# A change to a kernel

A Trainium2 kernel in Tile for eight cores. Each change is traced through the code before it is run; then its result is given, and at the end why.

## The reference

~~~python
import numpy as np
import jax
import jax.numpy as jnp
def _softmax(x, axis=-1):
    return jax.nn.softmax(x, axis=axis)
def _gelu(x):
    return jax.nn.gelu(x, approximate=True)
def _silu(x):
    return jax.nn.silu(x)
def _sigmoid(x):
    return jax.nn.sigmoid(x)
def _layernorm(x, axis=-1, eps=1e-05):
    m = jnp.mean(x, axis=axis, keepdims=True)
    v = jnp.var(x, axis=axis, keepdims=True)
    return (x - m) / jnp.sqrt(v + eps)
def _scatter_add(tgt, idx, src, axis=0):
    return tgt.at[idx].add(src)
def _segment_sum(src, seg, n):
    return jax.ops.segment_sum(src, seg, n)
kernel_name = 'mk_macaron_d1_jaxref_r4_bfa9d4'
def setup_float32(seed: int=0):
    np.random.seed(seed)
    _w = jnp.asarray
    def _L0_attn_setup():
        import math
        import jax, jax.numpy as jnp
        import numpy as np
        A = 256
        H = 16
        HS = A // H
        M = 64
        ITERS = 6
        def split_heads(t):
            B, L, _ = t.shape
            return t.reshape(B, L, H, HS).transpose(0, 2, 1, 3)
        def moore_penrose_pinv(x, num_iter):
            abs_x = jnp.abs(x)
            col = abs_x.sum(axis=-1).max(axis=-1)
            row = abs_x.sum(axis=-2).max(axis=-1)
            z = jnp.swapaxes(x, -1, -2) / (col * row)[..., None, None]
            I = jnp.eye(x.shape[-1], dtype=x.dtype)
            for _ in range(num_iter):
                xz = x @ z
                z = 0.25 * z @ (13.0 * I - xz @ (15.0 * I - xz @ (7.0 * I - xz)))
            return z
        key = jax.random.key(0)
        ks = jax.random.split(key, 6)
        x = jax.random.normal(ks[0], (4, 1024, A), dtype=jnp.float32)
        s = 1.0 / math.sqrt(A)
        Wk = jax.random.normal(ks[1], (A, A), dtype=jnp.float32) * s
        Wq = jax.random.normal(ks[2], (A, A), dtype=jnp.float32) * s
        Wv = jax.random.normal(ks[3], (A, A), dtype=jnp.float32) * s
        Wo = jax.random.normal(ks[4], (A, A), dtype=jnp.float32) * s
        bo = jnp.zeros((A,), dtype=jnp.float32)
        return {'x': x, 'Wk': Wk, 'Wq': Wq, 'Wv': Wv, 'Wo': Wo, 'bo': bo}
    _L0_attn_in = _L0_attn_setup()
    def _L0_ffn_setup():
        import jax, jax.numpy as jnp
        import numpy as np
        B, S, H, F, E = (1, 512, 256, 512, 8)
        def _swiglu(x, wg, wu, wd):
            return jax.nn.silu(x @ wg.T) * (x @ wu.T) @ wd.T
        key = jax.random.key(0)
        ks = jax.random.split(key, 8)
        sc = 1.0 / np.sqrt(H)
        scf = 1.0 / np.sqrt(F)
        return {'hidden_states': jax.random.normal(ks[0], (B, S, H), jnp.float32), 'gate_w': jax.random.normal(ks[1], (E, H), jnp.float32) * sc, 'shared_gate': jax.random.normal(ks[2], (F, H), jnp.float32) * sc, 'shared_up': jax.random.normal(ks[3], (F, H), jnp.float32) * sc, 'shared_down': jax.random.normal(ks[4], (H, F), jnp.float32) * scf, 'r_gate': jax.random.normal(ks[5], (E, F, H), jnp.float32) * sc, 'r_up': jax.random.normal(ks[6], (E, F, H), jnp.float32) * sc, 'r_down': jax.random.normal(ks[7], (E, H, F), jnp.float32) * scf}
    _L0_ffn_in = _L0_ffn_setup()
    _d = {'L0_attn_x': _L0_attn_in['x'], 'L0_attn_Wk': _L0_attn_in['Wk'], 'L0_attn_Wq': _L0_attn_in['Wq'], 'L0_attn_Wv': _L0_attn_in['Wv'], 'L0_attn_Wo': _L0_attn_in['Wo'], 'L0_attn_bo': _L0_attn_in['bo'], 'L0_ffn_gate_w': _L0_ffn_in['gate_w'], 'L0_ffn_shared_gate': _L0_ffn_in['shared_gate'], 'L0_ffn_shared_up': _L0_ffn_in['shared_up'], 'L0_ffn_shared_down': _L0_ffn_in['shared_down'], 'L0_ffn_r_gate': _L0_ffn_in['r_gate'], 'L0_ffn_r_up': _L0_ffn_in['r_up'], 'L0_ffn_r_down': _L0_ffn_in['r_down']}
    _x0 = _d['L0_attn_x']
    _d['L0_attn_x'] = jax.random.normal(jax.random.fold_in(jax.random.key(0), 1), (8, 512, 256), dtype=_x0.dtype)
    del _x0
    return _d
def reference_float32(L0_attn_x, L0_attn_Wk, L0_attn_Wq, L0_attn_Wv, L0_attn_Wo, L0_attn_bo, L0_ffn_gate_w, L0_ffn_shared_gate, L0_ffn_shared_up, L0_ffn_shared_down, L0_ffn_r_gate, L0_ffn_r_up, L0_ffn_r_down):
    def _L0_attn_ref(x, Wk, Wq, Wv, Wo, bo):
        import math
        import jax, jax.numpy as jnp
        import numpy as np
        A = 256
        H = 16
        HS = A // H
        M = 64
        ITERS = 6
        def split_heads(t):
            B, L, _ = t.shape
            return t.reshape(B, L, H, HS).transpose(0, 2, 1, 3)
        def moore_penrose_pinv(x, num_iter):
            abs_x = jnp.abs(x)
            col = abs_x.sum(axis=-1).max(axis=-1)
            row = abs_x.sum(axis=-2).max(axis=-1)
            z = jnp.swapaxes(x, -1, -2) / (col * row)[..., None, None]
            I = jnp.eye(x.shape[-1], dtype=x.dtype)
            for _ in range(num_iter):
                xz = x @ z
                z = 0.25 * z @ (13.0 * I - xz @ (15.0 * I - xz @ (7.0 * I - xz)))
            return z
        B, L, _ = x.shape
        k = split_heads(x @ Wk)
        q = split_heads(x @ Wq)
        v = split_heads(x @ Wv)
        q = q / math.sqrt(HS)
        denom = L // M
        q_l = q.reshape(B, H, M, denom, HS).sum(axis=-2) / denom
        k_l = k.reshape(B, H, M, denom, HS).sum(axis=-2) / denom
        s1 = jax.nn.softmax(jnp.einsum('bhld,bhmd->bhlm', q, k_l), axis=-1)
        s2 = jax.nn.softmax(jnp.einsum('bhmd,bhnd->bhmn', q_l, k_l), axis=-1)
        s3 = jax.nn.softmax(jnp.einsum('bhmd,bhld->bhml', q_l, k), axis=-1)
        z_star = moore_penrose_pinv(s2, ITERS)
        out = s1 @ (z_star @ (s3 @ v))
        out = out.transpose(0, 2, 1, 3).reshape(B, L, A)
        return out @ Wo + bo
    def _L0_ffn_ref(hidden_states, gate_w, shared_gate, shared_up, shared_down, r_gate, r_up, r_down):
        import jax, jax.numpy as jnp
        import numpy as np
        B, S, H, F, E = (1, 512, 256, 512, 8)
        def _swiglu(x, wg, wu, wd):
            return jax.nn.silu(x @ wg.T) * (x @ wu.T) @ wd.T
        b, s, h = hidden_states.shape
        x = hidden_states.reshape(-1, h)
        shared_out = _swiglu(x, shared_gate, shared_up, shared_down)
        logits = x @ gate_w.T
        top_id = jnp.argmax(logits, axis=-1)
        score = jax.nn.sigmoid(jnp.max(logits, axis=-1))
        xs = x * score[:, None]
        def body(acc, ws):
            wg, wu, wd, e = ws
            xe = jnp.where((top_id == e)[:, None], xs, 0.0)
            return (acc + _swiglu(xe, wg, wu, wd), None)
        acc0 = jnp.zeros_like(x)
        routed_out, _ = jax.lax.scan(body, acc0, (r_gate, r_up, r_down, jnp.arange(E)))
        return (shared_out + routed_out).reshape(b, s, h)
    x = L0_attn_x
    x = x + 0.5 * _L0_ffn_ref(_layernorm(x, axis=-1), L0_ffn_gate_w, L0_ffn_shared_gate, L0_ffn_shared_up, L0_ffn_shared_down, L0_ffn_r_gate, L0_ffn_r_up, L0_ffn_r_down)
    x = x + _L0_attn_ref(_layernorm(x, axis=-1), L0_attn_Wk, L0_attn_Wq, L0_attn_Wv, L0_attn_Wo, L0_attn_bo)
    x = x + 0.5 * _L0_ffn_ref(_layernorm(x, axis=-1), L0_ffn_gate_w, L0_ffn_shared_gate, L0_ffn_shared_up, L0_ffn_shared_down, L0_ffn_r_gate, L0_ffn_r_up, L0_ffn_r_down)
    return x
_drawn_inputs = setup_float32
def setup_float32(seed=0):
    import zlib
    import numpy as np
    out = dict(_drawn_inputs(seed))
    spreads = {'L0_attn_bo': (0.0, 0.1)}
    factors = {}
    for name, (base, spread) in spreads.items():
        noise = np.random.default_rng([zlib.crc32(name.encode()), seed]).standard_normal(out[name].shape)
        drawn = base * np.exp(spread * noise) if base else spread * noise
        out[name] = jnp.asarray(drawn.astype(out[name].dtype))
    for name, factor in factors.items():
        out[name] = (out[name] * factor).astype(out[name].dtype)
    return out
def setup_inputs():
    return {k: jnp.asarray(v).astype(jnp.bfloat16) for k, v in setup_float32(0).items()}
def reference(**inputs):
    out = reference_float32(**{k: v.astype(jnp.float32) for k, v in inputs.items()})
    return jax.tree.map(lambda v: v.astype(jnp.bfloat16), out)
~~~

## The kernel

This version passes the check below. Parts that the changes do not touch are left out, as marked.

~~~python
import concourse.bass as bass
import concourse.tile as tile
from concourse import mybir
from concourse.replica_groups import CoreAddress, get_dma_mask_from_physical, logical_to_physical_core_id
BF = mybir.dt.bfloat16
F16 = mybir.dt.float16
F32 = mybir.dt.float32
ALU = mybir.AluOpType
ACTF = mybir.ActivationFunctionType
AX = mybir.AxisListType
ALL = ("core_a", "core_b", "hbm")
def input_shard_spec():
# ... lines 13 to 18 left out
def A(t):
    return t[tuple(slice(None) for _ in t.shape)]
def bc(ap, dim, n):
    shape = list(ap.shape)
    shape[dim] = n
    return ap.broadcast_to(shape)
class K:
    def __init__(self, tc, ins, outs):
# ... lines 27 to 33 stand in the diff
        nc = self.nc
        sb = self.sb
        import numpy as np
        import ml_dtypes
        p = np.arange(128)
        cols = {}
# ... lines 40 to 47 stand in the diff
        ind[row == 0, :64] = -1.0
        ind[row == 1, 64:] = -1.0
        cols["ind"] = ind
        cols["pool16"] = (p[:, None] // 8 == np.arange(16)[None]) * 0.125
        half = (p[:, None] // 64 == np.arange(2)[None]).astype(float)
        cols["bones"] = np.repeat(half, 64, axis=1)
        cols["b32"] = np.repeat(half, 16, axis=1)
        def table(cols, npdt, dt, nm, eng):
            data = np.concatenate(list(cols.values()), axis=1).astype(npdt)
            t = sb([data.shape[0], data.shape[1]], dt, nm)
            eng.dma_start(out=t[:], in_=A(nc.inline_tensor(data, name="tab_" + nm)))
            o = 0
            for k, v in cols.items():
                setattr(self, k, t[:, o:o + v.shape[1]])
                o += v.shape[1]
        table({"idb": cols.pop("idb")}, ml_dtypes.bfloat16, BF, "cid", nc.sync)
        def later():
            fc = {}
            fc["sid"] = p[:, None] + 128.0 * np.arange(8)[None]
            fc["rev8"] = np.tile(8.0 - np.arange(8)[None], (128, 4))
            fc["mask2"] = (p[:, None] % 32 // 16 == np.arange(2)[None]).astype(float)
            fc["hm"] = half
# ... lines 70 to 77 stand in the diff
            table(hc, np.float16, F16, "cf16", nc.sync)
        self.eps = sb([128, 1], F32, "eps")
        nc.vector.memset(self.eps[:], 1e-5)
        self.ones = sb([128, 128], BF, "ones")
        nc.vector.memset(self.ones[:], 1.0)
        self.nones = sb([128, 128], BF, "nones")
# ... lines 84 to 87 left out
    def copy(self, eng, out, in_):
        if eng == "a":
            self.nc.scalar.copy(out, in_)
        else:
            self.nc.vector.tensor_copy(out, in_)
    def wpiece(self, pieces, out, nat, tag="ps"):
        nc = self.nc
        for i0 in range(0, len(pieces), 4):
            part = pieces[i0:i0 + 4]
            n = len(part) * 128
            pt = self.ps([128, n], BF, tag)
            for i, (m, a, j) in enumerate(part):
                nc.tensor.transpose(pt[:, i * 128:(i + 1) * 128], nat[m][:, a, j * 128:(j + 1) * 128], self.idb[:])
            self.copy("da"[i0 // 4 % 2], out[:, i0 * 128:i0 * 128 + n], pt[:])
    def layernorm(self, x, nm, engs):
# ... lines 103 to 112 left out
        nc.scalar.activation(ln[:], mv[:, :, 1], ACTF.Ln, bias=self.eps[:])
        nc.scalar.activation(rs[:], ln[:], ACTF.Exp, scale=-0.5)
        if "a" in engs:
            nc.vector.scalar_tensor_tensor(nmr[:], mv[:, :, 0], -1.0, rs[:], ALU.mult, ALU.mult)
        hi = self.sb([128, 4, 256], BF, nm + "hi")
        for c in range(4):
            if engs[c] == "a":
                nc.scalar.activation(hi[:, c, :], x[c], ACTF.Identity, scale=rs[:, c:c + 1], bias=nmr[:, c:c + 1])
            else:
                nc.vector.tensor_scalar(hi[:, c, :], x[c], mv[:, c, 0:1], rs[:, c:c + 1], ALU.subtract, ALU.mult)
        return hi, rs
    def split(self, src, nm, shape, tags=(None, None)):
        hi, lo = self.sb(shape, BF, nm + "_h", tag=tags[0]), self.sb(shape, BF, nm + "_l", tag=tags[1])
        self.nc.vector.tensor_copy(A(hi), src)
        self.nc.vector.tensor_tensor(A(lo), src, A(hi), ALU.subtract)
        return hi, lo
    def gate_weights(self, gw):
        nc, sb = self.nc, self.sb
        sm = sb([8, 1], F32, "gsm")
        nc.vector.reduce_sum(sm[:], gw[:], AX.X)
        nc.vector.tensor_scalar(sm[:], sm[:], 1.0 / 256, None, ALU.mult)
        gc = sb([8, 256], F32, "gc")
        nc.vector.tensor_scalar(gc[:], gw[:], sm[:], None, ALU.subtract)
# ... lines 136 to 138 left out
        for k in range(2):
            for h in range(2):
                nc.tensor.transpose(gp[:, k, h, :], parts[k][:, h * 128:(h + 1) * 128], self.idb[0:8, 0:8])
        nc.vector.tensor_copy(self.gwT[:], gp[:])
    def logits1(self, xT):
        lg = self.ps([128, 4, 8], tag="pv")
        for c in range(4):
            for k in range(4):
                self.nc.tensor.matmul(lg[:, c, :], xT[:, k % 2, c * 128:(c + 1) * 128], self.gwT[:, k // 2, k % 2, :], start=(k == 0), stop=(k == 3))
        return lg
    def wo_gate(self):
        nc, sb = self.nc, self.sb
        tp = self.ps([128, 2, 256], BF)
        for h in range(2):
            for d in range(2):
                nc.tensor.transpose(tp[:, h, d * 128:(d + 1) * 128], self.wo[:, d, h * 128:(h + 1) * 128], self.idb[:])
        woT = sb([128, 2, 256], BF, "woT")
        nc.scalar.copy(woT[:], tp[:])
        bp = self.ps([128, 2, 2], BF)
        for h in range(2):
            nc.tensor.transpose(bp[:, h, 0:1], self.bo[0:1, h * 128:(h + 1) * 128], self.idb[0:1, 0:1])
        boT = sb([128, 2], BF, "boT")
        nc.vector.tensor_copy(boT[:], bp[:, :, 0])
        gp = self.ps([128, 2, 8])
        for d in range(2):
            for k in range(4):
                nc.tensor.matmul(gp[:, d, :], woT[:, k % 2, d * 128:(d + 1) * 128], self.gwT[:, k // 2, k % 2, :], start=(k == 0), stop=(k == 3))
        self.wog = self.split(gp[:], "wog", [128, 2, 8])
        gb = self.ps([1, 8])
        for k in range(4):
            nc.tensor.matmul(gb[:], boT[:, k % 2:k % 2 + 1], self.gwT[:, k // 2, k % 2, :], start=(k == 0), stop=(k == 3))
        self.bog = self.split(gb[:], "bog", [1, 8])
# ... lines 171 to 182 left out
        lg = self.ps([128, 4, 8], tag="pv")
# ... lines 184 to 192 left out
    def xtrans(self, xn, out, engs):
        nc = self.nc
        for h in range(2):
            pt = self.ps([128, 512], BF)
# ... lines 197 to 207 left out
    def ffn(self, x, xs, nm, two_phase, logits, engs):
        nc, tc = self.nc, self.tc
        sb, ps = self.sb, self.ps
        PE = mybir.EngineType.PE
        with tc.manual_schedule(engines={PE}):
# ... lines 213 to 218 left out
            with tc.high_priority():
                mx = sb([128, 4], F32, "mx")
                nc.vector.reduce_max(mx[:], lg[:], AX.X)
                eq = sb([128, 4, 8], F32, "eq")
                nc.vector.tensor_tensor(eq[:], lg[:], bc(mx[:].unsqueeze(2), 2, 8), ALU.is_ge)
                nc.vector.tensor_mul(eq[:], eq[:], self.rev8[:])
                mc = sb([128, 4], F32, "mc")
                nc.vector.reduce_max(mc[:], eq[:], AX.X)
                oh = sb([128, 4, 8], BF, "oh")
                nc.vector.tensor_tensor(oh[:], eq[:], bc(mc[:].unsqueeze(2), 2, 8), ALU.is_equal)
                sc = sb([128, 4], F32, "sc")
                nc.vector.tensor_tensor(sc[:], mx[:], rs[:], ALU.mult)
                ex = nc.scalar.activation(sc[:], sc[:], ACTF.Exp, scale=-1.0)
# ... lines 232 to 238 left out
            with tc.high_priority():
# ... lines 240 to 247 left out
                nc.vector.reduce_sum(rank[:], t[:], AX.X)
                slot = sb([128, 4], F32, "slot")
                nc.vector.tensor_scalar(slot[:], mc[:], -128.0, 1024.0, ALU.mult, ALU.add)
# ... lines 251 to 253 left out
                nc.vector.scalar_tensor_tensor(slot[:], ov[:], 4096.0, slot[:], ALU.mult, ALU.add)
            hT = sb([128, 2, 512], BF, "fhT")
            with tc.high_priority():
                self.xtrans(hi, hT, "ad" if two_phase else "aa")
            P = sb([128, 4, 1024], BF, "P", tag="big1")
            for c in range(4):
                nc.vector.tensor_scalar(P[:, c, :], self.iotas[:], slot[:, c:c + 1], sc[:, c:c + 1], ALU.is_equal, ALU.mult)
            dg = sb([128, 4, 128], F16, "dg")
            for c in range(4):
                nc.vector.tensor_scalar(dg[:, c, :], self.idh[:], slot[:, c:c + 1], None, ALU.mult)
            ovs = sb([128, 1], F32, "ovs")
            nc.vector.reduce_sum(ovs[:], ov[:], AX.X)
# ... lines 266 to 275 left out
            def shared_act(f, gu):
                sg = self.sbuf2.tile([128, 512], BF, name=f"ssg{f}{nm}", tag="ssg")
                with tc.issue_after(pre.ins):
                    nc.scalar.activation(sg[:], gu[0][:], ACTF.Silu)
                nc.vector.scalar_tensor_tensor(sh[:, f, :], gu[1][:], 0.5, sg[:], ALU.mult, ALU.mult)
# ... lines 281 to 290 left out
            nc.scalar.copy(srow[:], srow_p[:])
# ... lines 292 to 295 left out
            PT = sb([128, 8, 512], BF, "PT", tag="big2")
            xsT = sb([128, 2, 1024], BF, "xsT")
            for hf in range(2):
                for h in range(2):
# ... lines 300 to 302 left out
                    self.copy("da"[h], xsT[:, h, hf * 512:(hf + 1) * 512], pp[:])
            ye = sb([128, 8, 256], BF, "ye")
            he = sb([128, 8, 512], BF, "he")
            sg = sb([128, 8, 512], BF, "sg")
            def W(e):
                return (self.wall[0][:, e, :], self.wall[1][:, e, :])
            def gu(p_, base, fn, e, fs):
                for i, f in enumerate(fs):
                    for h in range(2):
                        nc.tensor.matmul(p_[:, i * 128:(i + 1) * 128], fn(W(e), h, f), xsT[:, h, e * 128:(e + 1) * 128], start=(h == 0), stop=(h == 1))
            def silu(e, g_):
                with tc.issue_after(pre.ins):
# ... lines 315 to 326 stand in the diff
                    silu(e, g_)
                    u_ = ps([128, 384])
                    gu(u_, 0, self.wu, e, range(3))
                    nc.vector.tensor_mul(he[:, e, :384], u_[:], sg[:, e, :384])
                for e in range(9):
                    if e < 8:
# ... lines 333 to 343 left out
                        u_ = ps([128, 512])
                        gu(u_, 0, self.wu, e, range(4))
                        nc.vector.tensor_mul(he[:, e, :], u_[:], sg[:, e, :])
                    if e:
                        down(e - 1)
            if two_phase:
# ... lines 350 to 356 stand in the diff
                    nc.tensor.matmul(y_, sh[:, f, c * 128:(c + 1) * 128], self.wd(self.shw, f), start=(f == 0), stop=False)
                for e in range(8):
                    nc.tensor.matmul(y_, PT[:, e, c * 128:(c + 1) * 128], ye[:, e, :], start=False, stop=(e == 7 and not two_phase))
                if two_phase:
                    nc.tensor.matmul(y_, self.idb[:], x[:, c, :], start=False, stop=True)
                else:
                    nc.vector.tensor_add(self.xo[:, c, :], y_, x[:, c, :])
        return fin
    def overflow(self, ovi, ov, oh, sc, hi, x, pre, nm, restore):
        nc, tc = self.nc, self.tc
        sb, ps = self.sb, self.ps
        cnt = nc.values_load(ovi[0:1, 0:1], min_val=0, max_val=512)
        with tc.If(cnt > 0), tc.manual_schedule(engines={mybir.EngineType.Activation}):
            nc.scalar.preload_act_table_set("silu_and_others")
            xs = sb([128, 4, 256], BF, "ovxs")
            for c in range(4):
                nc.vector.tensor_scalar(xs[:, c, :], hi[:, c, :], sc[:, c:c + 1], None, ALU.mult)
            xT = sb([128, 2, 512], BF, "ovxT")
            self.xtrans(xs, xT, "da")
            m = sb([128, 4, 8], F32, "ovm")
            nc.vector.tensor_tensor(m[:], oh[:], bc(ov[:].unsqueeze(2), 2, 8), ALU.mult)
            nc.vector.tensor_scalar(m[:], m[:], 0.5, None, ALU.mult)
            with tc.For_i(0, 8) as e:
                W = [w[:, bass.ds(e, 1), :].rearrange("p a f -> p (a f)") for w in self.wall]
# ... lines 381 to 383 left out
                for f in range(4):
                    g_, u_ = ps([128, 512]), ps([128, 512])
                    for h in range(2):
                        nc.tensor.matmul(g_[:], self.wg(W, h, f), xT[:, h, :], start=(h == 0), stop=(h == 1))
                    for h in range(2):
                        nc.tensor.matmul(u_[:], self.wu(W, h, f), xT[:, h, :], start=(h == 0), stop=(h == 1))
                    s_ = sb([128, 512], BF, "ovs_")
# ... lines 391 to 397 stand in the diff
            if restore:
                nc.scalar.preload_act_table_set("natural_log_exp_and_others")
    def attn(self, x1p):
        nc, tc = self.nc, self.tc
        sb, ps = self.sb, self.ps
# ... lines 403 to 416 stand in the diff
                        nc.tensor.matmul(dst[:, d, :], w[:, h, d * 128:(d + 1) * 128], xlT[:, h, :], start=(h == 0), stop=(h == 1))
            QL = sb([128, 2, 2, 64], BF, "QL")
            KL = sb([128, 2, 2, 64], BF, "KL")
            for par in range(2):
# ... lines 421 to 428 stand in the diff
                    nc.tensor.matmul(l2[g][:, d, :], QL[r, d], klT[r, d, :], start=True, stop=True)
            m2 = [sb([128, 4], F32, f"m2{G}") for G in range(2)]
            e2 = [sb([128, 4, 64], F32, f"e2{G}") for G in range(2)]
            r2 = [sb([128, 4], F32, f"r2{G}") for G in range(2)]
            for G in range(2):
                for gl in range(2):
                    nc.vector.reduce_max(m2[G][:, 2 * gl:2 * gl + 2], l2[2 * G + gl][:], AX.X, negate=True)
            for i in range(4):
                nc.scalar.activation(e2[0][:, i, :], l2[i // 2][:, i % 2, :], ACTF.Exp, bias=m2[0][:, i:i + 1], accum_out=r2[0][:, i:i + 1])
            for gl in range(2):
                i = slice(2 * gl, 2 * gl + 2)
                nc.vector.tensor_tensor(e2[1][:, i, :], l2[2 + gl][:], bc(m2[1][:, i].unsqueeze(2), 2, 64), ALU.add)
            nc.scalar.activation(e2[1][:], e2[1][:], ACTF.Exp)
            for G in range(2):
# ... lines 443 to 518 stand in the diff
            xnT = sb([128, 2, 512], BF, "fhT")
            for h in range(2):
                pt = ps([128, 512], BF)
                for c in range(4):
                    nc.tensor.transpose(pt[:, c * 128:(c + 1) * 128], xn[:, c, h * 128:(h + 1) * 128], self.idb[:])
                self.copy("ad"[h], xnT[:, h, :], pt[:])
                yield
# ... lines 526 to 532 stand in the diff
                    nc.tensor.matmul(p_[:], w[:, h, d * 128:(d + 1) * 128], xnT[:, h, :], start=(h == 0), stop=(h == 1))
                nc.scalar.mul(dst[:, d, :], p_[:], scale)
            v = sb([128, 4, 8, 33], BF, "v")
            nc.gpsimd.memset(v[:, :, :, 32:33], 1.0)
            def s3max(d):
                bank = [ps([128, 512]) for g in range(4)]
                for g in range(4):
                    r = slice(32 * g, 32 * g + 32)
                    nc.tensor.matmul(bank[g][:], QL[r, d], kT[r, d, :], start=True, stop=True)
                for g in range(4):
                    nc.vector.reduce_max(self.m3[:, d, g, 0:1], bank[g][:], AX.X)
            def s1max(d):
                bank = [ps([128, 4, 2, 64]) for g in range(4)]
                for c in range(4):
                    for g in range(4):
                        r = slice(32 * g, 32 * g + 32)
# ... lines 549 to 587 stand in the diff
                        r = slice(32 * g, 32 * g + 32)
                        nc.tensor.matmul(bank[g][:, c, :], self.nones[r, :], m3T[r, d, :], start=True, stop=False)
                    for g in range(4):
                        r = slice(32 * g, 32 * g + 32)
# ... lines 592 to 598 stand in the diff
                    nc.tensor.matmul(wp[:, p, :], E3[:, c, p, :], v[:, c, p, :], start=(c == 0), stop=(c == 3))
                if p == 3:
                    yield
            rw = sb([128, 8, 1], F32, "rw")
            nc.vector.reciprocal(rw[:], wp[:, :, 32:33])
            Wst = sb([128, 8, 16], BF, "Wst")
            for par in range(2):
                r = slice(par * 64, par * 64 + 64)
# ... lines 607 to 647 stand in the diff
        fill = filler()
        for it in range(6):
            run = [steps(G, it) for G in range(2)]
            for s_ in range(3):
                for G in range(2):
                    with tc.high_priority():
                        next(run[G])
# ... lines 655 to 661 stand in the diff
        with tc.high_priority():
            Mb = self.Mb
            mp = ps([128, 8, 16], tag="pv")
            for G in range(2):
                for i in range(4):
# ... lines 667 to 673 stand in the diff
            num = [ps([128, 512], tag="pv") for d in range(2)]
            for d in range(2):
                for g in range(4):
                    nc.tensor.matmul(num[d][g * 32:(g + 1) * 32, :], Mb[:, d * 4 + g], T["E1"][:, d * 4 + g, :], start=True, stop=True)
            for hf in range(2):
                t = slice(hf * 256, hf * 256 + 256)
                for d in range(2):
                    nc.vector.tensor_mul(oT[:, d, t], num[d][:, t], T["rden"][:, d, t])
            for c in range(4):
                for d in range(2):
                    nc.tensor.matmul(xp[c][:], oT[:, d, c * 128:(c + 1) * 128], self.wo[:, d, :], start=False, stop=(d == 1))
        return xp, oT
    def run(self):
        tc, nc, ins = self.tc, self.nc, self.ins
        self.n = 0
        groups = [list(range(8))]
        with tc.sbuf_pool(name="sbuf", bufs=1) as self.sbuf, tc.sbuf_pool(name="sbuf2", bufs=2) as self.sbuf2, \
                tc.psum_pool(name="psum", bufs=4) as self.psum:
# ... lines 692 to 696 left out
            def load(d, pre, k, a, eng, key):
                i = ("gate", "up", "down").index(k) + (3 if d is shn else 0)
                d[k] = every[:, i].rearrange("p c f -> p (c f)").rearrange("p (a f) -> p a f", a=a)
                eng.dma_start(out=d[k], in_=A(ins[key]).flatten().rearrange("(a p f) -> p a f", a=a, p=128))
# ... lines 701 to 704 left out
            nc.sync.dma_start(out=x[:], in_=A(ins["L0_attn_x"]).flatten().rearrange("(c p f) -> p c f", c=4, p=128))
# ... lines 706 to 711 left out
            for k in ("q", "k", "v", "o"):
                t = sb([128, 2, 256], BF, "w" + k)
                setattr(self, "w" + k, t)
                nc.sync.dma_start(out=t[:], in_=A(ins["L0_attn_W" + k]).flatten().rearrange("(a p f) -> p a f", a=2, p=128))
            self.bo = sb([128, 256], BF, "bo")
            nc.gpsimd.memset(self.bo[:], 0.0)
            nc.sync.dma_start(out=self.bo[0:1, :], in_=A(ins["L0_attn_bo"]).unsqueeze(0))
# ... lines 719 to 724 stand in the diff
            wown = [sb([128, n], BF, f"wown{i}") for i, n in enumerate((1792, 1280))]
            self.wall = [sb([128, 8, n], BF, f"wall{i}") for i, n in enumerate((1792, 1280))]
            self.shw = [sb([128, n], BF, f"shw{i}") for i, n in enumerate((1792, 1280))]
            pa = [("gate", a, j) for j in range(2) for a in range(4)] + [("up", a, j) for j in range(2) for a in range(3)]
            pb = [("up", 3, j) for j in range(2)] + [("down", a, j) for j in range(4) for a in range(2)]
            PE = mybir.EngineType.PE
            with tc.manual_schedule(engines={PE}):
                self.wpiece(pa, wown[0], own)
                self.wpiece(pb, wown[1], own)
                with tc.collective(replica_groups=groups, shared_outs=[self.wall[0][:], self.wall[1][:]], sems=2) as cc:
                    for i in range(2):
                        cc.remote_dma_broadcast_einops(self.wall[i][:], wown[i][:], remote_sem=cc.sems[i], repeat="R p f -> S p R f")
                    for i in range(2):
                        cc.wait_inc(cc.sems[i], 16, acquire=[self.wall[i][:]])
                xT = sb([128, 2, 512], BF, "xT")
                self.xtrans(x, xT, "da")
# ... lines 741 to 745 left out
            x1p = self.ffn(x, [x[:, c, :] for c in range(4)], "f1", True, lambda: self.logits1(xT), "dddd")
            x2p, oT = self.attn(x1p)
            x2 = sb([128, 4, 256], F32, "x2")
            self.ffn(x2, [t[:] for t in x2p], "f2", False, lambda: self.logits2(oT), "dada")
            self.send(every, self.xo, groups)
    def send(self, every, xo, groups):
        tc, nc = self.tc, self.nc
        out = self.outs[0]
        with tc.collective(replica_groups=groups, shared_outs=[every[:]], sems=4) as cc:
            for arm in tc.SwitchCoreId([mybir.EngineType.Pool]):
                r = arm.logical % 8
                base = arm.logical - r
                if r == 0:
# ... lines 759 to 761 left out
                    for c in range(4):
                        cc.wait_inc(cc.sems[c], n, acquire=[every[:, :, c, :]])
                    cc.wait_entry_barrier(synchronizes=[every[:]])
                else:
                    pid, rid, mask = self.route(arm, r, 0)
                    for c in range(4):
                        cc.remote_dma(every[:, r, c, :], xo[:, c, :], remote_sem=cc.sems[c], pid=pid, routing_id=rid, dma_engine_mask=mask)
# ... lines 769 to 779 left out
~~~

## The check

Each version is built for the chip and then run in the instruction-level simulator with its race detector on. The run must end, and the outputs must be finite and agree with the reference within bounds. A version can fail by a data race, a semaphore race, a deadlock, NaN or inf, wrong values, a read of memory that it has not written, or a refusal by the build. The simulator fills memory that was never written with NaN and refuses most reads of bytes that still belong to an earlier tile. Tile gives a tile its slot at its first write; tiles of one tag take their slots in the order in which the code first writes them, while other ready work may be reordered; a deadlock over slots is found when the kernel is built.

## Change 1, to the kernel above

~~~diff
--- before.py
+++ after.py
@@ -27,7 +27,7 @@
         self.tc, self.nc, self.ins, self.outs = tc, tc.nc, ins, outs
     def ps(self, shape, dt=F32, tag="ps"):
         self.n += 1
-        return self.psum.tile(shape, dt, name=f"{tag}{self.n}", tag=tag, bufs={"ps": 6, "pv": 2}[tag])
+        return self.psum.tile(shape, dt, name=f"{tag}{self.n}", tag=tag, bufs={"ps": 4, "pv": 2, "pw": 2}[tag])
     def sb(self, shape, dt, name, tag=None):
         return self.sbuf.tile(shape, dt, name=name, tag=tag or name)
     def consts(self):
@@ -40,8 +40,7 @@
         cols["idb"] = np.eye(128)
         cols["U"] = (p[:, None] < p[None, :]).astype(float)
         cols["ist"] = (p[:, None] % 64 == np.arange(64)[None]).astype(float)
-        for k, f in (("i13", 13.0),):
-            cols[k] = np.tile(cols["ist"] * f, (1, 4))
+        cols["i13"] = -13.0 * cols["ist"]
         cols["i7"] = -7.0 * cols.pop("ist")
         row = np.arange(128) % 32
         ind = np.zeros((128, 128))
@@ -70,8 +69,6 @@
             table(fc, np.float32, F32, "cf32", nc.sync)
             self.rev8 = self.rev8.rearrange("p (a b) -> p a b", a=4)
             table(cols, ml_dtypes.bfloat16, BF, "cbf", nc.sync)
-            for k in ("i13",):
-                setattr(self, k, getattr(self, k).rearrange("p (a b) -> p a b", a=4))
             self.bones = self.bones.rearrange("p (a b) -> p a b", a=2)
             self.b32 = self.b32.rearrange("p (a b) -> p a b", a=2)
             hc = {"idh": np.eye(128), "iotas": np.tile(np.arange(1024.0)[None], (128, 1))}
@@ -315,12 +312,13 @@
                     nc.scalar.activation(sg[:, e, :], g_[:], ACTF.Silu)
             last = [None]
             def down(e):
-                y_ = ps([128, 256])
+                y_ = ps([128, 256], tag="pw")
                 for f in range(4):
                     nc.tensor.matmul(y_[:], he[:, e, f * 128:(f + 1) * 128], self.wd(W(e), f), start=(f == 0), stop=(f == 3))
                 last[0] = nc.scalar.copy(ye[:, e, :], y_[:])
                 nc.vector.tensor_scalar(PT[:, e, :], srow[:], self.sid[:, e:e + 1], 0.5, ALU.is_equal, ALU.mult)
             if two_phase:
+                self.wo_gate()
                 for e in range(8):
                     g_ = ps([128, 512])
                     gu(g_, 0, self.wg, e, range(4))
@@ -350,7 +348,7 @@
                 with tc.issue_after(last[0].ins):
                     nc.scalar.preload_act_table_set("natural_log_exp_and_others")
             self.overflow(ovi, ov, oh, sc, hi, x, pre, nm, two_phase)
-            fin = [ps([128, 256], tag="pv" if c < 2 else "ps")[:] for c in range(4)]
+            fin = [ps([128, 256])[:] for c in range(4)]
             for c in range(4):
                 y_ = fin[c]
                 for f in range(4):
@@ -391,7 +389,7 @@
                     nc.scalar.activation(s_[:], g_[:], ACTF.Silu)
                     nc.vector.tensor_mul(h_[:, f, :], u_[:], s_[:])
                 for c in range(4):
-                    y_ = ps([128, 256])
+                    y_ = ps([128, 256], tag="pw")
                     for f in range(4):
                         nc.tensor.matmul(y_[:], h_[:, f, c * 128:(c + 1) * 128], self.wd(W, f), start=(f == 0), stop=(f == 3))
                     nc.vector.scalar_tensor_tensor(x[:, c, :], y_[:], me[:, c, :], x[:, c, :], ALU.mult, ALU.add)
@@ -403,14 +401,14 @@
         with tc.high_priority():
             xn, _ = self.layernorm(x1p, "a", "dada")
         with tc.high_priority():
-            xlp = ps([128, 2, 64])
+            xlp = ps([128, 2, 64], tag="pv")
             for h in range(2):
                 for c in range(4):
                     nc.tensor.matmul(xlp[:, h, c * 16:(c + 1) * 16], xn[:, c, h * 128:(h + 1) * 128], self.pool16[:], start=True, stop=True)
             xlT = sb([128, 2, 64], BF, "xlT")
             nc.vector.tensor_copy(xlT[:], xlp[:])
-            qlp = ps([128, 2, 64])
-            klp = ps([128, 2, 64])
+            qlp = ps([128, 2, 64], tag="pw")
+            klp = ps([128, 2, 64], tag="pw")
             for dst, w in ((qlp, self.wq), (klp, self.wk)):
                 for d in range(2):
                     for h in range(2):
@@ -421,8 +419,8 @@
                 nc.vector.tensor_scalar(QL[:, :, par, :], qlp[:], self.mask2[:, par:par + 1], 0.25, ALU.mult, ALU.mult)
             klT = sb([128, 2, 64], BF, "klT")
             nc.scalar.copy(klT[:], klp[:])
-            X, XT, cc = [], [], []
-            l2 = [ps([128, 2, 64]) for g in range(4)]
+            X, XT, XX, cc = [], [], [], []
+            l2 = [ps([128, 2, 64], tag="pv" if g % 2 else "pw") for g in range(4)]
             for d in range(2):
                 for g in range(4):
                     r = slice(32 * g, 32 * g + 32)
@@ -443,76 +441,79 @@
                 if G:
                     nc.vector.reduce_sum(r2[1][:], e2[1][:], AX.X)
                 nc.vector.reciprocal(r2[G][:], r2[G][:])
-                Xd = sb([128, 4, 64], BF, f"X{G}")
-                nc.vector.tensor_tensor(Xd[:], e2[G][:], bc(r2[G][:].unsqueeze(2), 2, 64), ALU.mult)
-                X.append(Xd)
+                XX.append(self.zy[G][2])
+                X.append(XX[G][:, 4:8])
+                nc.vector.tensor_tensor(X[G], e2[G][:], bc(r2[G][:].unsqueeze(2), 2, 64), ALU.mult)
             for G in range(2):
-                xt = ps([128, 4, 64], BF)
+                xt = ps([128, 4, 64], BF, tag="pw")
                 for i in range(4):
                     for par in range(2):
                         r = slice(par * 64, par * 64 + 64)
                         nc.tensor.transpose(xt[r, i, :], X[G][r, i, :], self.idb[r, r])
-                XTd = sb([128, 4, 64], BF, f"XT{G}")
-                nc.scalar.copy(XTd[:], xt[:])
-                XT.append(XTd)
+                XT.append(XX[G][:, 0:4])
+                nc.scalar.copy(XT[G], xt[:])
             for G in range(2):
-                cs = ps([128, 4, 64])
-                nc.tensor.matmul(cs[:], self.bones[:], X[G][:], start=True, stop=True)
+                cs = ps([128, 4, 64], tag="pv")
+                nc.tensor.matmul(cs[:], self.bones[:], X[G], start=True, stop=True)
                 cm = sb([128, 4], F32, f"cm{G}")
                 nc.vector.reduce_max(cm[:], cs[:], AX.X)
                 nc.vector.reciprocal(cm[:], cm[:])
                 cc.append(bc(cm[:].unsqueeze(2), 2, 64))
         x1h = sb([128, 4, 256], BF, "x1h", tag="sh")
         x1l = sb([128, 4, 256], BF, "x1l", tag="xsT")
-        for c in range(4):
-            nc.scalar.copy(x1h[:, c, :], x1p[c])
-            nc.vector.tensor_tensor(x1l[:, c, :], x1p[c], x1h[:, c, :], ALU.subtract)
+        x1f = sb([128, 4, 256], F32, "x1f", tag="x2")
+        for c in range(4):
+            nc.scalar.copy(x1f[:, c, :], x1p[c])
+            nc.gpsimd.tensor_copy(x1h[:, c, :], x1f[:, c, :])
+            nc.gpsimd.tensor_tensor(x1l[:, c, :], x1f[:, c, :], x1h[:, c, :], ALU.subtract)
         def mm(out, l, rr, start=True, stop=True):
             for i in range(4):
                 for par in range(2):
                     r = slice(par * 64, par * 64 + 64)
-                    nc.tensor.matmul(out[r, i, :], l[r, i, :], rr[r, i, :], start=start, stop=stop)
-        y, z = list(X), list(XT)
-        def mm2(out, l0, r0, l1, r1):
-            for i in range(4):
-                for j, (l, rr) in enumerate(((l0, r0), (l1, r1))):
-                    for par in range(2):
-                        r = slice(par * 64, par * 64 + 64)
-                        lh = l[r, i, :] if len(l.shape) == 3 else l[r, :]
-                        nc.tensor.matmul(out[r, i, :], lh, rr[r, i, :], start=(j == 0), stop=(j == 1))
+                    nc.tensor.matmul(out[r, i, :], l[r, i, :], rr[r, i, :], start=start, stop=stop and (start or i == 3))
+        def diag(out, k, rr):
+            for par in range(2):
+                r = slice(par * 64, par * 64 + 64)
+                nc.tensor.matmul(out[r], k[r], rr[r], start=True, stop=False)
+        zy = list(XX)
         def steps(G, it):
             def tl(nm, n=1):
                 return self.sbuf2.tile([128, n * 4, 64], BF, name=f"{nm}{G}_{it}", tag=f"{nm}{G}")
-            STT, TT = nc.vector.scalar_tensor_tensor, nc.vector.tensor_tensor
-            Am, H, AV, zy = tl("A"), tl("H"), tl("AV", 2), tl("zy", 2)
+            last = it == 5
+            Am, H, AV, new = tl("A"), tl("H"), tl("AV", 2), self.zy[G][it % 2]
+            z, y = zy[G][:, 0:4], zy[G][:, 4:8]
             a = ps([128, 4, 64], tag="pv")
-            mm(a, XT[G], z[G])
+            mm(a, XT[G], z)
             if it == 0:
-                TT(Am[:], a[:], cc[G], ALU.mult)
+                nc.vector.tensor_tensor(Am[:], a[:], cc[G], ALU.mult)
             else:
                 nc.scalar.copy(Am[:], a[:])
-            STT(H[:], Am[:], 15.0, self.i13[:], ALU.mult, ALU.subtract)
-            yield
-            b = ps([128, 8, 64], tag="pv")
-            mm(b[:, 0:4], Am, Am)
-            mm2(b[:, 4:8], self.i7, y[G], Am, y[G])
+            nc.vector.tensor_scalar(H[:], Am[:], 15.0, None, ALU.mult)
+            yield
+            b = ps([128, 8, 64], tag="pw")
+            diag(b, self.i7, zy[G][:, 4:12])
+            mm(b[:, 4:8], Am, Am, start=False, stop=False)
+            mm(b[:, 0:4], Am, y, start=False)
             nc.scalar.copy(AV[:], b[:])
-            A2, V = AV[:, 0:4], AV[:, 4:8]
-            yield
-            b = ps([128, 8, 64], tag="pv")
-            if it < 5:
-                mm2(b[:, 0:4], V, A2, y[G], H)
-            mm2(b[:, 4:8], A2, V, H, y[G])
+            V, A2 = AV[:, 0:4], AV[:, 4:8]
+            yield
+            c = ps([128, 8, 64], tag="pv")
+            j = 4 if last else 0
+            diag(c[:, j:], self.i13, zy[G][:, j:8])
+            if not last:
+                mm(c[:, 0:4], y, H, start=False, stop=False)
+            mm(c[:, 4:8], H, y, start=False, stop=False)
+            if not last:
+                mm(c[:, 0:4], V, A2, start=False, stop=False)
+            mm(c[:, 4:8], A2, V, start=False)
             if it == 0:
                 for j in range(2):
-                    STT(zy[:, 4 * j:4 * j + 4], b[:, 4 * j:4 * j + 4], -0.25, cc[G], ALU.mult, ALU.mult)
+                    nc.vector.scalar_tensor_tensor(new[:, 4 * j:4 * j + 4], c[:, 4 * j:4 * j + 4], -0.25, cc[G], ALU.mult, ALU.mult)
+            elif G:
+                nc.vector.tensor_scalar(new[:, j:8], c[:, j:], -0.25, None, ALU.mult)
             else:
-                j = 4 if it == 5 else 0
-                if G:
-                    nc.vector.tensor_scalar(zy[:, j:], b[:, j:], -0.25, None, ALU.mult)
-                else:
-                    nc.scalar.mul(zy[:, j:], b[:, j:], -0.25)
-            z[G], y[G] = zy[:, 0:4], zy[:, 4:8]
+                nc.scalar.mul(new[:, j:8], c[:, j:], -0.25)
+            zy[G] = new
             yield
         T = {}
         def filler():
@@ -526,7 +527,7 @@
             kT = sb([128, 2, 512], BF, "kT")
             qT = sb([128, 2, 512], BF, "qT")
             for par in range(2):
-                nc.vector.tensor_scalar(KL[:, :, par, :], klT[:], self.mask2[:, par:par + 1], None, ALU.mult)
+                nc.gpsimd.tensor_scalar(KL[:, :, par, :], klT[:], self.mask2[:, par:par + 1], None, ALU.mult)
             def proj(dst, w, d, scale):
                 p_ = ps([128, 512])
                 for h in range(2):
@@ -549,39 +550,16 @@
                         nc.tensor.matmul(bank[g][:, c], qT[r, d, c * 128:(c + 1) * 128], KL[r, d], start=True, stop=True)
                 for g in range(4):
                     nc.vector.reduce_max(self.m1[:, :, d, g, 0:2], bank[g][:], AX.X)
-            proj(kT, self.wk, 0, 1.0)
-            yield
-            s3max(0)
-            yield
-            proj(kT, self.wk, 1, 1.0)
-            yield
-            s3max(1)
-            yield
-            proj(qT, self.wq, 0, 0.25)
-            yield
-            s1max(0)
-            yield
-            proj(qT, self.wq, 1, 0.25)
-            yield
-            s1max(1)
-            yield
-            for c in range(4):
-                p_ = ps([128, 8, 32])
-                for h in range(2):
-                    nc.tensor.matmul(p_[:], xnT[:, h, c * 128:(c + 1) * 128], self.wv[:, h, :], start=(h == 0), stop=(h == 1))
-                nc.scalar.copy(v[:, c, :, 0:32], p_[:])
-                if c % 2:
-                    yield
-            self.wo_gate()
-            yield
-            m3p = ps([128, 2, 128], BF)
-            for d in range(2):
-                nc.tensor.transpose(m3p[:, d, :], self.m3[:, d].rearrange("p a b -> p (a b)"), self.idb[:])
+            E3 = sb([128, 4, 8, 128], BF, "E3", tag="big1")
+            E1 = sb([128, 8, 512], BF, "E1", tag="big2")
             m3T = sb([128, 2, 128], BF, "m3T")
-            nc.vector.tensor_copy(m3T[:], m3p[:])
-            yield
-            E3 = sb([128, 4, 8, 128], BF, "E3", tag="big1")
-            for d in range(2):
+            m1T = sb([128, 2, 512], BF, "m1T")
+            rden = sb([128, 2, 512], F32, "rden", tag="ye")
+            T["E1"], T["rden"] = E1, rden
+            def e3(d):
+                m3p = ps([128, 128], BF)
+                nc.tensor.transpose(m3p[:], self.m3[:, d].rearrange("p a b -> p (a b)"), self.idb[:])
+                nc.vector.tensor_copy(m3T[:, d], m3p[:])
                 bank = [ps([128, 4, 128]) for g in range(4)]
                 for c in range(4):
                     for g in range(4):
@@ -592,7 +570,65 @@
                         nc.tensor.matmul(bank[g][:, c, :], kT[r, d, c * 128:(c + 1) * 128], QL[r, d], start=False, stop=True)
                 for g in range(4):
                     nc.scalar.activation(E3[:, :, d * 4 + g, :], bank[g][:], ACTF.Exp)
+            def e1(d):
+                m1p = ps([128, 512], BF)
+                for c in range(4):
+                    nc.tensor.transpose(m1p[:, c * 128:(c + 1) * 128], self.m1[:, c, d].rearrange("p a b -> p (a b)"), self.idb[:])
+                self.copy("d", m1T[:, d, :], m1p[:])
+                bank = [ps([128, 512]) for g in range(4)]
+                for g in range(4):
+                    r = slice(32 * g, 32 * g + 32)
+                    nc.tensor.matmul(bank[g][:], KL[r, d], qT[r, d, :], start=True, stop=False)
+                for g in range(4):
+                    r = slice(32 * g, 32 * g + 32)
+                    nc.tensor.matmul(bank[g][:], self.ind[r, :], m1T[r, d, :], start=False, stop=True)
+                for g in range(4):
+                    nc.scalar.activation(E1[:, d * 4 + g, :], bank[g][:], ACTF.Exp)
+            def vproj(c):
+                p_ = ps([128, 8, 32])
+                for h in range(2):
+                    nc.tensor.matmul(p_[:], xnT[:, h, c * 128:(c + 1) * 128], self.wv[:, h, :], start=(h == 0), stop=(h == 1))
+                nc.scalar.copy(v[:, c, :, 0:32], p_[:])
+            def den(d):
+                dn = ps([128, 512])
+                for g in range(4):
+                    nc.tensor.matmul(dn[g * 32:(g + 1) * 32, :], self.b32[:], E1[:, d * 4 + g, :], start=True, stop=True)
+                nc.scalar.activation(rden[:, d, :], dn[:], ACTF.Ln)
+                nc.scalar.activation(rden[:, d, :], rden[:, d, :], ACTF.Exp, scale=-1.0)
+            self.x1T = [sb([128, 2, 512], BF, "x1hT", tag="xT"), sb([128, 2, 512], BF, "x1lT", tag="x")]
+            def x1t(i, h):
+                pt = ps([128, 512], BF)
+                for c in range(4):
+                    nc.tensor.transpose(pt[:, c * 128:(c + 1) * 128], (x1h, x1l)[i][:, c, h * 128:(h + 1) * 128], self.idb[:])
+                self.copy("d", self.x1T[i][:, h, :], pt[:])
+            for d in range(2):
+                proj(kT, self.wk, d, 1.0)
                 yield
+                s3max(d)
+                yield
+            for d in range(2):
+                proj(qT, self.wq, d, 0.25)
+                yield
+            e3(0)
+            yield
+            s1max(0)
+            yield
+            e3(1)
+            yield
+            s1max(1)
+            yield
+            for c in range(4):
+                vproj(c)
+                if c % 2:
+                    yield
+            e1(0)
+            yield
+            den(0)
+            yield
+            e1(1)
+            yield
+            den(1)
+            yield
             wp = ps([128, 8, 33])
             for p in range(8):
                 for c in range(4):
@@ -607,41 +643,9 @@
                 nc.vector.tensor_tensor(Wst[r], wp[r, :, par * 16:par * 16 + 16], bc(rw[r], 2, 16), ALU.mult)
             T["W"] = Wst
             yield
-            m1T = sb([128, 2, 512], BF, "m1T")
-            for d in range(2):
-                m1p = ps([128, 512], BF)
-                for c in range(4):
-                    nc.tensor.transpose(m1p[:, c * 128:(c + 1) * 128], self.m1[:, c, d].rearrange("p a b -> p (a b)"), self.idb[:])
-                self.copy("da"[d], m1T[:, d, :], m1p[:])
-                yield
-            E1 = sb([128, 8, 512], BF, "E1", tag="big2")
-            rden = sb([128, 2, 512], F32, "rden", tag="ye")
-            T["E1"], T["rden"] = E1, rden
-            for d in range(2):
-                bank = [ps([128, 512]) for g in range(4)]
-                for g in range(4):
-                    r = slice(32 * g, 32 * g + 32)
-                    nc.tensor.matmul(bank[g][:], KL[r, d], qT[r, d, :], start=True, stop=False)
-                for g in range(4):
-                    r = slice(32 * g, 32 * g + 32)
-                    nc.tensor.matmul(bank[g][:], self.ind[r, :], m1T[r, d, :], start=False, stop=True)
-                for g in range(4):
-                    nc.scalar.activation(E1[:, d * 4 + g, :], bank[g][:], ACTF.Exp)
-                yield
-            for d in range(2):
-                dn = ps([128, 512])
-                for g in range(4):
-                    nc.tensor.matmul(dn[g * 32:(g + 1) * 32, :], self.b32[:], E1[:, d * 4 + g, :], start=True, stop=True)
-                nc.scalar.activation(rden[:, d, :], dn[:], ACTF.Ln)
-                nc.scalar.activation(rden[:, d, :], rden[:, d, :], ACTF.Exp, scale=-1.0)
-                yield
-            self.x1T = [sb([128, 2, 512], BF, "x1hT", tag="xT"), sb([128, 2, 512], BF, "x1lT", tag="x")]
-            for i, t in enumerate((x1h, x1l)):
+            for i in range(2):
                 for h in range(2):
-                    pt = ps([128, 512], BF)
-                    for c in range(4):
-                        nc.tensor.transpose(pt[:, c * 128:(c + 1) * 128], t[:, c, h * 128:(h + 1) * 128], self.idb[:])
-                    self.copy("ad"[h], self.x1T[i][:, h, :], pt[:])
+                    x1t(i, h)
                     yield
             self.logits_x1()
             yield
@@ -655,7 +659,7 @@
                 next(fill, None)
         for _ in fill:
             pass
-        xp = [ps([128, 256]) for c in range(4)]
+        xp = [ps([128, 256], tag="pw" if c < 2 else "ps") for c in range(4)]
         for c in range(4):
             for i, (l, r_) in enumerate(((self.idb, x1h[:, c, :]), (self.idb, x1l[:, c, :]), (self.ones, self.bo[:]))):
                 nc.tensor.matmul(xp[c][:], l[:], r_, start=(i == 0), stop=False)
@@ -667,7 +671,7 @@
                     p = 4 * (i % 2) + 2 * G + i // 2
                     for par in range(2):
                         r = slice(par * 64, par * 64 + 64)
-                        nc.tensor.matmul(mp[r, p, :], y[G][r, i, :], T["W"][r, p, :], start=True, stop=True)
+                        nc.tensor.matmul(mp[r, p, :], zy[G][r, 4 + i, :], T["W"][r, p, :], start=True, stop=True)
             for par in range(2):
                 nc.vector.tensor_copy(Mb[64 * par:64 * par + 64, :, par, :], mp[64 * par:64 * par + 64])
             oT = sb([128, 2, 512], BF, "oT")
@@ -719,6 +723,10 @@
             self.m3 = sb([128, 2, 4, 32], BF, "m3")
             self.m1 = sb([128, 4, 2, 4, 32], BF, "m1")
             self.Mb = sb([128, 8, 2, 16], BF, "Mb")
+            self.zy = [[sb([128, 12, 64], BF, f'zy{G}{i}') for i in range(3)] for G in range(2)]
+            for G in range(2):
+                for i in range(3):
+                    nc.gpsimd.memset(self.zy[G][i][:, 8:12], 0.0)
             for t in (self.m3, self.m1, self.Mb):
                 nc.gpsimd.memset(A(t), 0.0)
             nc.scalar.preload_act_table_set("natural_log_exp_and_others")
~~~

### Trace

1. The hunks in order.
- `ps`: "ps" goes from 6 banks to 4, "pv" stays 2, "pw" is new with 2.
- `consts`: `i13` becomes `-13.0 * ist`, [128,64], and its rearrange goes.
- `down` and the overflow `y_` move to "pw". `self.wo_gate()` moves into ffn, phase one. `fin` takes four "ps".
- `attn` head: `xlp`, `qlp`, `klp`, `l2`, `xt`, `cs` move to "pv"/"pw". X and XT move into `self.zy[G][2]`.
- `x1f`, F32, tag "x2", is filled by ScalarE. GpSimd makes `x1h` and `x1l`, and also KL.
- `mm`, `diag`, `steps`: one bank per group opened by a wide matmul; iterates sit in `self.zy[G][it % 2]`.
- `filler`: same work in a new order, now `e3`, `e1`, `vproj`, `den`, `x1t`.
- Tail: `xp` takes two "pw" and two "ps"; `mp` reads `zy[G][r, 4 + i, :]`.
- `run`: six [128,12,64] tiles with columns 8:12 zeroed.

2. PSUM total: 4 + 2 + 2 = 8 banks of 2 KiB, exactly the eight that the Trainium skill's PSUM page gives. The widest tiles, [128,8,64] F32 and [128,512] F32, are 2048 bytes, one bank each.

3. `i13`: the expression reads `cols["ist"]` before `cols.pop("ist")` on the next line, so the key exists. `diag` uses `k[r]` with r = 0:64 or 64:128, giving a [64,64] stationary operand holding -13 or -7 times the identity. Both values are exact in BF16.

4. Is `wo_gate` moved ahead of its inputs? It reads `self.wo` and `self.bo`, loaded in `run` before `self.ffn`, and `self.gwT`, which `logits1` already read in the same ffn. Its tiles `tp`, `bp`, `gp`, `gb` take four "ps" turns; each has a reader not dependent on a later PE instruction (`woT`, `boT`, the splits). With PE in code order, the g_ that follows needs one of these slots free, such as that of `tp`, whose copy does not need g_. The copies use a function present in every table set.

5. "ps" with four banks, first trips. Phase one needs g_ and u_, two at a time. `fin` c = 0..3 takes all four; the `down` tiles are on "pw", so they do not compete. In attn the four stay live until the layernorm and `nc.scalar.copy(x1f[:, c, :], x1p[c])` have read them. Could a reader wait on a new "ps" tile? Everything between is on "pv" or "pw", and the first "ps" tile is the filler's `pt`. The readers need no such tile, so no cycle.

6. Head slots. `xlp` takes pv; `qlp`, `klp` take both pw. `l2` is pw, pv, pw, pv for g = 0..3. l2[0] and l2[2] need `qlp` and `klp` released, by the QL operations and `nc.scalar.copy(klT[:], klp[:])`. The l2 matmuls consume QL and klT anyway, so these releases precede them. l2[3] needs `xlp`, released by `xlT`. `xt` then takes two pw, `cs` two pv, each after the l2 readers.

7. Filler slots. `e3(0)`: `m3p` is slot one, banks 0..2 the other three, bank 3 reuses m3p's slot. Its release is the copy to `m3T`, which the first bank matmul reads; no cycle. In `e1`, `m1p` is released by a copy depending only on its transposes, which come first. `s3max` and `s1max` use exactly four banks. The last trips, `wp` and `x1t`, need one or two.

8. Filler order. `e3(d)` reads kT[d], QL and m3[:, d]; `s3max(d)` came before, as did `proj(kT)`. `e1(d)` reads qT, KL, m1[:, c, d]; `s1max(d)` came before. `den(d)` reads the four E1 planes of d, written by `e1(d)`. `wp` reads E3 planes 0..7 and all v chunks, all written. `x1t` reads x1h and x1l, written before the filler starts.

9. The new GpSimd operands klT, KL, mask2, x1f, x1h, x1l and the zy tiles are all SBUF, so the prohibition on PSUM is kept. The GpSimd page of the Trainium skill warns that consecutive Pool instructions are not a barrier between cores. Here x1l reads x1h on the same partitions, and the ordering of tile accesses is generated besides. `x1f` and `x2` share tag "x2", both 4096 bytes; x1f is written first, and x2's first write waits for the GpSimd readers, which depend on nothing in f2.

10. Accumulation in `b`, it = 0. `diag(b, self.i7, zy[G][:, 4:12])` writes 8*64 = 512 columns on partitions 0:64 with start, then on 64:128. Does the second start erase the first? A start clears only the quadrants written, 0-1 then 2-3, so no. Columns 0:4 hold -7y; columns 4:8 receive -7 times the zeros of 8:12, opening them. Then Am·Am adds to 4:8 and Am·y to 0:4. `V, A2 = AV[:, 0:4], AV[:, 4:8]` matches that swapped layout.

11. Stops: with start=False, `stop and (start or i == 3)` stops at i = 3 for each half, the last matmul of that half. Earlier columns have no stop of their own. The Trainium skill says last_mm has no observable effect on hardware; the group of each half is ended before the ScalarE copy in any case. The `a` matmuls keep start and stop on every slice.

12. Accumulation in `c`. Old: z' from VᵀA2 + yᵀ(15A - 13I), y' from A2ᵀV + (15A - 13I)ᵀy. New: H = 15A, and diag supplies -13z and -13y. As z = yᵀ, yᵀ(-13I) = -13z; the algebra agrees. At it = 0 both are unscaled with `cc` applied once at the end, so -13XT and -13X agree too. At it = 5, j = 4: diag opens c[:, 4:8], then H·y and A2·V follow, and `new[:, 4:8]` alone is written and alone read by `mp`. Nothing reads c[:, 0:4].

13. Iterate buffers: it 0 reads buffer 2 and writes 0; it 1 reads 0, writes 1; it 2 reads 1, writes 0; it 5 reads 0, writes 1. Buffer 2, holding XT for every `a`, is never overwritten. The zero columns 8:12 exist in all three and writes stop at 8.

14. Precision: 15A near 15 rounds by up to 1/32, where 15A - 13 near 2 rounded by up to 1/128. Am's own BF16 rounding times 15 already gives about 1/32 to 1/16. After the quarter the new error is under 0.01 relative, of the existing size; iteration damps earlier errors.

15. Tail: `xp` holds two pw and two ps; `mp` and `num` use pv. In f2 the transposes have two ps free, and `down` waits on pw until the xp tiles are read. The lines that read them into x2 are left out; the printed layernorm reads need no pw tile.

16. SBUF: zy 6*1536 = 9216 bytes replaces 4096 plus 2048 and 384 from the table, net +2688. The full total cannot be formed from the printed lines.

17. Forecast: no fault found. The riskiest access is the accumulation onto b[:, 4:8], closed by the full-width start matmul over the zeroed columns 8:12. Residual risk lies in the four-bank "ps" pool around left-out lines, the partial stops and rounding.

Verdict before the run: it passes the check (chance of passing: 80 in 100).

### Result

The version passed the check.

## Why change 1 passed

A near version gave wrong values:

~~~text
AssertionError: relative error 1.911529e-01 > 2e-2
assert 0.1911529409100848 < 0.02
~~~

From that version to this one:

~~~diff
--- before.py
+++ after.py
@@ -442,5 +442,5 @@
                     nc.vector.reduce_sum(r2[1][:], e2[1][:], AX.X)
                 nc.vector.reciprocal(r2[G][:], r2[G][:])
-                XX.append(self.zy[G][1])
+                XX.append(self.zy[G][2])
                 X.append(XX[G][:, 4:8])
                 nc.vector.tensor_tensor(X[G], e2[G][:], bc(r2[G][:].unsqueeze(2), 2, 64), ALU.mult)
@@ -724,7 +724,7 @@
             self.m1 = sb([128, 4, 2, 4, 32], BF, "m1")
             self.Mb = sb([128, 8, 2, 16], BF, "Mb")
-            self.zy = [[sb([128, 12, 64], BF, f'zy{G}{i}') for i in range(2)] for G in range(2)]
+            self.zy = [[sb([128, 12, 64], BF, f'zy{G}{i}') for i in range(3)] for G in range(2)]
             for G in range(2):
-                for i in range(2):
+                for i in range(3):
                     nc.gpsimd.memset(self.zy[G][i][:, 8:12], 0.0)
             for t in (self.m3, self.m1, self.Mb):
~~~

The easiest place to break is the storage of `XT[G]`. It is no longer a tile of its own but the slice `XX[G][:, 0:4]` of an iterate buffer. Every one of the six iterations reads it in `mm(a, XT[G], z)`, while the iterates alternate through `self.zy[G][it % 2]`. The passing version holds XT in `self.zy[G][2]`, an index that `it % 2` never gives, so the transpose survives until it = 5.

In the near version the line was `XX.append(self.zy[G][1])` with only two buffers. It 0 writes buffer 0. It 1 reads buffer 0, forms its `a` correctly, then writes its new iterate into buffer 1, over XT. From it 2 to it 5, four of six iterations for each G, `a` multiplies by an iterate where XT belongs. The pseudo-inverse comes out finite and wrong. Every access is ordered and every byte written, so a value comparison is what catches it. The message, "relative error 1.911529e-01 > 2e-2", names no tensor, but the two versions differ only in this index and the buffer count, which pins the cause. The rule comes from the code: an operand read in every iteration may not sit in columns of a buffer that the rotation rewrites before the operand's last read. The near fault on a chip was not run; the same overwrite follows from program order there.

The trace in hindsight. Step 13 decided it: it 1 writes buffer 1, it 5 writes buffer 1, and buffer 2, "holding XT for every `a`, is never overwritten". That is exactly what the near version lacked. Step 17 called the sum onto b[:, 4:8] the riskiest access; the near run shows that the life of XT deserved that place. The recounts hold: 2048 bytes a bank, 9216 - 4096 - 2048 - 384 = 2688 bytes. The pass settles, for the build and simulator, the four-bank "ps" pool, the partial stops, the SBUF space and the rounding of 15A. Steps 15 and 17 touched left-out lines, and step 16 could not form the full space total.

To carry over. When a loop-invariant operand is moved into one of the buffers that an iteration rotates through, list which buffer each trip writes and check that none is the invariant's before its last read.
